# A change to a kernel

A Trainium2 kernel in raw Bass. Each change is traced through the code before it is run; then its result is given, and at the end why.

## The inputs

From the reference program:

~~~python
kernel_name = 'mk_macaron_d1_jaxref_r8_193f40'
~~~

The reference program's inputs, by name, type and shape:

~~~text
L0_attn_x: float32 [2, 1024, 512]
L0_attn_wq: float32 [512, 512]
L0_attn_wk: float32 [512, 512]
L0_attn_wv: float32 [512, 512]
L0_attn_wo: float32 [512, 512]
L0_ffn_w1: int32 [5504, 64]
L0_ffn_s1: float32 [11008]
L0_ffn_w2: int32 [5504, 64]
L0_ffn_s2: float32 [11008]
L0_ffn_w3: int32 [5504, 64]
L0_ffn_s3: float32 [11008]
~~~

## The kernel

This version passes the check below. Parts that the changes do not touch are left out, as marked.

~~~python
from contextlib import ExitStack
import numpy as np
import concourse.bass as bass
from concourse import mybir
F32 = mybir.dt.float32
F32R = mybir.dt.float32r
BF16 = mybir.dt.bfloat16
I32 = mybir.dt.int32
ALU = mybir.AluOpType
ACT = mybir.ActivationFunctionType
AX = mybir.AxisListType
P = 128
B, T, C = 2, 1024, 512
TOK = B * T
H, D = 32, 16
# ... lines 16 to 20 left out
TILES = TOK // P
CHUNK = 512
CT = CHUNK // P
# ... lines 24 to 28 left out
QT = T // P
ONES = D + 1
HALF = T // 2
# ... lines 32 to 39 left out
def weights_phase(nc, d, k):
# ... lines 41 to 45 left out
    RPP = 4 * HT
    R2 = HID * C // (2 * GROUP) // P
    BANKS = 6
    with ExitStack() as ctx:
        sb = lambda n, s, t: ctx.enter_context(nc.sbuf_tensor(n, s, t))
# ... lines 51 to 55 left out
        turned = [ctx.enter_context(nc.psum_tensor(f"wt{i}", [P, 4, P], F32)) for i in range(BANKS)]
# ... lines 57 to 70 left out
        x_in = [sem(f"w_x_in{i}") for i in range(2)]
# ... lines 72 to 75 left out
        def scaled_groups(w, s):
            rows = RPP if w < 2 else R2
            out = deq[w % 2][:, 0:rows, s, :]
            return out.bitcast(I32), scales[w][:, 0:rows, s:s + 1].broadcast_to([P, rows, GROUP]), out
        def source(w, g):
# ... lines 81 to 90 left out
        def bank(w, g):
            _, rows, cols = source(w, g)
            return turned[(w * HT + g) % BANKS][0:rows, :, 0:cols]
        with nc.Block() as block:
            @block.sync
            def _(sp):
# ... lines 97 to 120 left out
                for t in range(TILES):
                    if t >= 2:
                        sp.wait_ge(x_seen, t - 1)
                    sp.dma_start(xs[t % 2][:, :], d["x"][t * P:(t + 1) * P, :]).then_inc(x_in[t % 2], 16)
# ... lines 125 to 141 left out
            def _(dve):
# ... lines 143 to 156 left out
                def see():
                    t = seen[0]
                    if t < TILES:
                        dve.wait_ge(x_in[t % 2], 16 * (t // 2 + 1))
# ... lines 161 to 175 left out
                dve.wait_ge(x_seen, TILES)
# ... lines 177 to 182 left out
                    act.wait_ge(odd_bits_ok, w + 1)
                    bits, _, out = scaled_groups(w, 1)
                    nc.scalar.activation(out, bits, ACT.Copy).then_inc(odd_float_ok, 1)
                def high_parts(w):
                    for g in range(HT):
                        act.wait_ge(turned_ok, w * HT + g + 1)
                        nc.scalar.activation(target(w, g, packs[w][1]), bank(w, g), ACT.Copy).then_inc(high_ok, 1)
                to_float(0)
                to_float(1)
                high_parts(0)
                to_float(2)
                high_parts(1)
                high_parts(2)
                act.wait_ge(var_ok, 1)
                nc.scalar.activation(k.std[:, :], k.var[:, :], ACT.Sqrt).then_inc(std_ok, 1)
            @block.tensor
            def _(pe):
                pe.wait_ge(ident_ok, 1)
                for w in range(3):
                    pe.wait_ge(even_ok, w + 1)
                    pe.wait_ge(odd_ok, w + 1)
                    for g in range(HT):
                        n = w * HT + g
                        if n >= BANKS:
                            pe.wait_ge(low_ok, n - BANKS + 1)
                        blocks, rows, cols = source(w, g)
                        for b, blk in enumerate(blocks):
                            at = turned[n % BANKS][0:rows, b, 0:cols]
                            last = nc.tensor.transpose(at, blk, k.ident[0:blk.shape[0], 0:blk.shape[0]])
                        last.then_inc(turned_ok, 1)
def load_function_table(nc, k, function):
    nc.scalar.activation(k.table_out[:, :], k.table_in[:, :], function)
def layernorm_factors(nc, dve, k, step, var_ok, std_ok, tiles=range(TILES)):
    for t in tiles:
        last = nc.vector.bn_aggr(k.moments[:, t, :], k.stats[:, t, :])
    last.then_inc(step, 1)
    dve.wait_ge(step, 1)
    nc.vector.tensor_scalar(k.var[:, :], k.moments[:, :, 1], EPS, None, ALU.add).then_inc(var_ok, 1)
    nc.vector.tensor_copy(k.mean[:, :], k.moments[:, :, 0])
    dve.wait_ge(std_ok, 1)
    nc.vector.reciprocal(k.rstd[:, :], k.std[:, :]).then_inc(step, 1)
    dve.wait_ge(step, 2)
def ffn_phase(nc, k, src, dst, tag, stats):
    with ExitStack() as ctx:
        sb = lambda n, s, t: ctx.enter_context(nc.sbuf_tensor(tag + n, s, t))
        ps = lambda n, s: ctx.enter_context(nc.psum_tensor(tag + n, s, F32))
        sem = lambda n: ctx.enter_context(nc.semaphore(tag + n))
        xnh = sb("xnh", [P, KC, CHUNK], F32R)
        xnl = sb("xnl", [P, KC, CHUNK], F32R)
        gh = sb("gh", [P, HT, CHUNK], F32R)
        gl = sb("gl", [P, HT, CHUNK], F32R)
        xr = [sb(f"xr{i}", [P, C], F32) for i in range(2)]
        sa = [sb(f"sa{i}", [P, CHUNK], F32) for i in range(2)]
        g32 = [sb(f"g{i}", [P, CHUNK], F32) for i in range(2)]
        res = [sb(f"res{i}", [P, C], F32) for i in range(2)]
        pa = [ps(f"pa{i}", [P, CHUNK]) for i in range(2)]
        pb = [ps(f"pb{i}", [P, CHUNK]) for i in range(2)]
        pt = [ps(f"pt{i}", [P, KC, P]) for i in range(2)]
        py = [ps(f"py{i}", [P, C]) for i in range(2)]
        x_in = [sem(f"x_in{i}") for i in range(2)]
        xn_ok = sem("xn_ok")
        xt_ok = sem("xt_ok")
        xh_ok = sem("xh_ok")
        xl_ok = sem("xl_ok")
        ab_ok = sem("ab_ok")
        sa_ok = sem("sa_ok")
        g_ok = sem("g_ok")
        gh_ok = sem("gh_ok")
        gl_ok = sem("gl_ok")
        y_ok = sem("y_ok")
        r_in = [sem(f"r_in{i}") for i in range(2)]
        out_ok = sem("out_ok")
        stat_ok = sem("stat_ok")
        stored = [sem(f"stored{i}") for i in range(2)]
        step, var_ok, std_ok = sem("step"), sem("var_ok"), sem("std_ok")
        w2_moved = sem("w2_moved")
        def rows(n):
            return src[bass.ds((n & (TILES - 1)) * P, P), :] if not isinstance(n, int) else src[n * P:(n + 1) * P, :]
        with nc.Block() as block:
            @block.sync
# ... lines 263 to 272 stand in the diff
                    sp.dma_start(xr[t % 2][:, :], rows(c * CT + CT + t)).then_inc(x_in[t % 2], 16)
                def store(c, t):
                    wait_alone(sp, stat_ok, c * CT + t + 1, x_in[0], 16)
                    sp.dma_start(dst[bass.ds((c * CT + t) * P, P), :], res[t % 2][:, :]).then_inc(stored[t % 2], 16)
                def load_residual(c, t):
                    wait_alone(sp, stored[t % 2], c * 32 + (t // 2 + 1) * 16, x_in[0], 16)
                    sp.dma_start(res[t % 2][:, :], rows(c * CT + t + 2)).then_inc(r_in[t % 2], 16)
                with sp.Fori(0, NCH) as c:
                    load_next(c, 0)
                    load_next(c, 1)
                    load_next(c, 2)
                    store(c, 0)
                    load_residual(c, 0)
                    load_next(c, 3)
                    for t in range(1, CT):
                        store(c, t)
                        load_residual(c, t)
                for i in range(2):
                    sp.wait_ge(stored[i], 16 * TILES // 2)
                    sp.wait_ge(r_in[i], 16 * (TILES // 2 + 1))
# ... lines 293 to 302 stand in the diff
                    at = slice(t * P, (t + 1) * P)
                    nc.vector.tensor_tensor(xnl[:, :, at], pt[t % 2][:, :, :], xnh[:, :, at].bitcast(F32),
                                            ALU.subtract).then_inc(xl_ok, 1)
                for t in range(2):
                    normalise(t, t, 16)
# ... lines 308 to 314 stand in the diff
                        dve.wait_ge(sa_ok, c * HT + ht + 1)
                        if ht >= 2:
                            dve.wait_ge(gl_ok, c * HT + ht - 1)
                        nc.vector.tensor_tensor(g32[ht % 2][0:n, :], sa[ht % 2][0:n, :], pb[ht % 2][0:n, :],
                                                ALU.mult).then_inc(g_ok, 1)
                        if ht in (4, 6):
                            t = (ht - 4) // 2
                            normalise(c * CT + CT + t, t, c * 32 + 48)
                    for t in range(CT):
                        low_part(c * CT + CT + t, t)
                        if t < 2:
                            normalise(c * CT + CT + t + 2, t, c * 32 + 64)
                        dve.wait_ge(y_ok, c * CT + t + 1)
                        dve.wait_ge(r_in[t % 2], c * 32 + (t // 2 + 1) * 16)
                        nc.vector.scalar_tensor_tensor(out=res[t % 2][:, :], in0=py[t % 2][:, :], scalar=0.5,
                                                       in1=res[t % 2][:, :], op0=ALU.mult,
                                                       op1=ALU.add).then_inc(out_ok, 1)
                        dve.wait_ge(out_ok, c * CT + t + 1)
                        if stats:
                            nc.vector.bn_stats(k.stats[:, bass.ds(c * CT + t, 1), :].rearrange("p a s -> p (a s)"),
                                               res[t % 2][:, :]).then_inc(stat_ok, 1)
                        else:
                            dve.sem_inc(stat_ok, 1)
                if stats:
                    dve.wait_ge(stat_ok, TILES)
                    layernorm_factors(nc, dve, k, step, var_ok, std_ok)
            @block.scalar
            def _(act):
                def high_part(n, t):
                    act.wait_ge(xt_ok, n + 1)
                    if isinstance(n, int) and n >= 2:
                        act.wait_ge(xl_ok, n - 1)
                    nc.scalar.activation(xnh[:, :, t * P:(t + 1) * P], pt[t % 2][:, :, :], ACT.Copy).then_inc(xh_ok, 1)
                load_function_table(nc, k, ACT.Silu)
                for t in range(CT):
                    high_part(t, t)
                with act.Fori(0, NCH) as c:
                    for ht in range(HT):
                        n = hidden_rows(ht)
                        act.wait_ge(ab_ok, c * HT + ht + 1)
                        if ht >= 2:
                            act.wait_ge(g_ok, c * HT + ht - 1)
                        nc.scalar.activation(sa[ht % 2][0:n, :], pa[ht % 2][0:n, :], ACT.Silu).then_inc(sa_ok, 1)
                        act.wait_ge(g_ok, c * HT + ht + 1)
                        nc.scalar.activation(gh[0:n, ht, :], g32[ht % 2][0:n, :], ACT.Copy).then_inc(gh_ok, 1)
                    for t in range(CT):
                        high_part(c * CT + CT + t, t)
                if stats:
                    act.wait_ge(var_ok, 1)
                    nc.scalar.activation(k.std[:, :], k.var[:, :], ACT.Sqrt).then_inc(std_ok, 1)
            @block.gpsimd
            def _(pool):
                pool.wait_ge(xl_ok, CT)
                for part, far in zip((k.w2h, k.w2l), k.w2_parts):
                    for r, t in ((P, slice(0, HT - 1)), (HLAST, slice(HT - 1, HT))):
                        near, far_ = part[0:r, t, :].bitcast(F32), far[0:r, t, :]
                        to, from_ = (far_, near) if stats else (near, far_)
                        pool.dma_start(to, from_).then_inc(w2_moved, 16)
                with pool.Fori(0, NCH) as c:
                    for ht in range(HT):
                        n = hidden_rows(ht)
                        pool.wait_ge(gh_ok, c * HT + ht + 1)
                        nc.gpsimd.tensor_tensor(gl[0:n, ht, :], g32[ht % 2][0:n, :], gh[0:n, ht, :].bitcast(F32),
                                                ALU.subtract).then_inc(gl_ok, 1)
                pool.wait_ge(w2_moved, 64)
            @block.tensor
            def _(pe):
                def turn(n, t):
                    pe.wait_ge(xn_ok, n + 1)
                    if not isinstance(n, int) or n >= 2:
                        pe.wait_ge(xl_ok, n - 1)
                    for c4 in range(KC):
                        last = nc.tensor.transpose(pt[t % 2][:, c4, :], xr[t % 2][:, c4 * P:(c4 + 1) * P],
                                                   k.ident[:, :])
                    last.then_inc(xt_ok, 1)
                def product(out, wh, wl, ht):
                    n = hidden_rows(ht)
                    pairs = [(w[:, c4, ht * P:ht * P + n], x[:, c4, :])
                             for c4 in range(KC) for w, x in parts_of_product(wh, wl, xnh, xnl)]
                    for i, (w, x) in enumerate(pairs):
                        last = nc.tensor.matmul(out, w, x, start=i == 0, stop=i == len(pairs) - 1)
                    return last
                for t in range(CT):
                    turn(t, t)
                with pe.Fori(0, NCH) as c:
                    pe.wait_ge(xl_ok, c * CT + CT)
                    for ht in range(HT):
                        n = hidden_rows(ht)
                        if ht >= 2:
                            pe.wait_ge(g_ok, c * HT + ht - 1)
                        product(pa[ht % 2][0:n, :], k.w1h, k.w1l, ht)
                        product(pb[ht % 2][0:n, :], k.w3h, k.w3l, ht).then_inc(ab_ok, 1)
                    if not stats:
                        pe.wait_ge(w2_moved, 64)
                    for t in range(CT):
                        turn(c * CT + CT + t, t)
                        if t >= 2:
                            pe.wait_ge(out_ok, c * CT + t - 1)
                        for ht in range(HT):
# ... lines 414 to 416 left out
                            at = slice(t * P, (t + 1) * P)
                            for i, (g, w) in enumerate(parts_of_product(gh, gl, k.w2h, k.w2l)):
                                last = nc.tensor.matmul(py[t % 2][:, :], g[0:n, ht, at], w[0:n, ht, :],
# ... lines 420 to 455 left out
def qkv_phase(nc, d, k, src):
    with ExitStack() as ctx:
        sb = lambda n, s, t: ctx.enter_context(nc.sbuf_tensor(n, s, t))
# ... lines 459 to 461 left out
        xr = [sb(f"qxr{i}", [P, C], F32) for i in range(2)]
# ... lines 463 to 475 left out
        x_in = [sem(f"x_in{i}") for i in range(2)]
        xn_ok, xt_ok, xh_ok, xl_ok = sem("xn_ok"), sem("xt_ok"), sem("xh_ok"), sem("xl_ok")
# ... lines 478 to 488 left out
        def rows(n):
            return src[bass.ds((n & (TILES - 1)) * P, P), :] if not isinstance(n, int) else src[n * P:(n + 1) * P, :]
        with nc.Block() as block:
            @block.sync
            def _(sp):
                for w in range(2):
                    weights.load(sp, w)
                for t in range(2):
                    sp.dma_start(xr[t][:, :], rows(t)).then_inc(x_in[t], 16)
                for w in range(2, 4):
                    weights.load(sp, w)
                for b in range(B):
                    with sp.Fori(0, QT // 2) as j:
                        i = j + b * (QT // 2)
                        for s in range(2):
                            wait_alone(sp, xt_ok, 2 * i + s + 1, x_in[0], 16)
                            sp.dma_start(xr[s][:, :], rows(2 * i + s + 2)).then_inc(x_in[s], 16)
                            toks = bass.ds((2 * j + s) * P, P)
                            rowsb = slice(b * C, (b + 1) * C)
                            for m, (hi, lo) in enumerate(((k.qh, k.ql), (k.kh, k.kl))):
                                wait_alone(sp, th_ok[m], 2 * i + s + 1, x_in[0], 16)
                                sp.dma_start(hi[rowsb, toks].rearrange("(g p) q -> p g q", p=P),
                                             th[m][:, :, :].bitcast(F32)).then_inc(th_out[m], 16)
                                wait_alone(sp, tl_ok[m], 2 * i + s + 1, x_in[0], 16)
                                sp.dma_start(lo[rowsb, toks].rearrange("(g p) q -> p g q", p=P),
                                             tl[m][:, :, :].bitcast(F32)).then_inc(tl_out[m], 16)
                            wait_alone(sp, v_ok, 2 * i + s + 1, x_in[0], 16)
                            sp.dma_start(k.v[b * (H // 4):(b + 1) * (H // 4), toks, :].rearrange("a q c -> q a c"),
                                         va[:, :, :].rearrange("p (a h) c -> p a (h c)", h=4)).then_inc(v_out, 16)
                for m in range(2):
                    sp.wait_ge(th_out[m], 16 * TILES)
                    sp.wait_ge(tl_out[m], 16 * TILES)
                    sp.wait_ge(x_in[m], 16 * (TILES // 2 + 1))
                sp.wait_ge(v_out, 16 * TILES)
# ... lines 523 to 526 left out
            def _(dve):
                def normalise(n, s, count):
                    dve.wait_ge(x_in[s], count)
                    at = (n & (TILES - 1)) if not isinstance(n, int) else n
                    nc.vector.tensor_scalar(xr[s][:, :], xr[s][:, :], k.mean[:, bass.ds(at, 1)],
                                            k.rstd[:, bass.ds(at, 1)], ALU.subtract, ALU.mult).then_inc(xn_ok, 1)
# ... lines 533 to 536 left out
                def angles(n, s):
                    at = (n & (QT - 1)) if not isinstance(n, int) else n
                    nc.vector.tensor_copy(turn[s][:, :].unsqueeze(2), k.rope[:, :, bass.ds(at, 1)])
# ... lines 540 to 553 left out
                def tile(n, s, count, first=False):
# ... lines 555 to 557 left out
                    normalise(n + 2, s, count)
# ... lines 559 to 565 left out
                normalise(0, 0, 16)
                normalise(1, 1, 16)
# ... lines 568 to 573 left out
                with dve.Fori(1, TILES // 2) as i:
# ... lines 575 to 577 left out
            def _(act):
                def high_x(n, s):
                    act.wait_ge(xt_ok, n + 1)
# ... lines 581 to 596 left out
                    nc.scalar.activation(va[:, :, 0:D], pj[2][:, :].rearrange("p (h c) -> p h c", c=D),
                                         ACT.Copy).then_inc(v_ok, 1)
                    for m in range(2):
                        act.wait_ge(rt_ok[m], n + 1)
                        if not first:
                            act.wait_ge(th_out[m], 16 * n)
                        nc.scalar.activation(th[m][:, :, :], pr[m][:, :, :], ACT.Copy).then_inc(th_ok[m], 1)
                for w in range(3):
                    weights.high_parts(act, w)
                high_x(0, 0)
                weights.high_parts(act, 3)
                act.wait_ge(ones_ok, 1)
                tile(0, 0, True)
                tile(1, 1)
                with act.Fori(1, TILES // 2) as i:
                    for s in range(2):
                        tile(2 * i + s, s)
            @block.tensor
            def _(pe):
                def turn_x(n, s):
                    pe.wait_ge(xn_ok, n + 1)
                    for c4 in range(KC):
                        last = nc.tensor.transpose(pt[:, c4, :], xr[s][:, c4 * P:(c4 + 1) * P], k.ident[:, :])
                    last.then_inc(xt_ok, 1)
                def project(m, s):
                    pairs = [(x[:, c4, :], w[:, c4, :]) for c4 in range(KC)
                             for x, w in parts_of_product(xh[s], xl[s], *parts[m])]
                    for i, (x, w) in enumerate(pairs):
                        last = nc.tensor.matmul(pj[m][:, :], x, w, start=i == 0, stop=i == len(pairs) - 1)
                    last.then_inc(pj_ok[m], 1)
                def tile(n, s, first=False):
                    pe.wait_ge(xl_ok, n + 1)
                    if not first:
                        pe.wait_ge(rope_ok[0], n)
                    project(0, s)
                    turn_x(n + 1, 1 - s)
                    if not first:
                        pe.wait_ge(rope_ok[1], n)
                    project(1, s)
                    if not first:
                        pe.wait_ge(v_ok, n)
                    project(2, s)
                    for m in range(2):
                        pe.wait_ge(rope_ok[m], n + 1)
                        if not first:
                            pe.wait_ge(tl_ok[m], n)
                        for c4 in range(KC):
                            last = nc.tensor.transpose(pr[m][:, c4, :], roped[m][:, c4 * P:(c4 + 1) * P],
                                                       k.ident[:, :])
                        last.then_inc(rt_ok[m], 1)
                for w in range(3):
                    weights.transpose(pe, w)
                turn_x(0, 0)
                weights.transpose(pe, 3)
                pe.wait_ge(weights.low, 4 * KC)
                tile(0, 0, True)
                tile(1, 1)
                with pe.Fori(1, TILES // 2) as i:
                    for s in range(2):
                        tile(2 * i + s, s)
HQ = QT // 2
PARTS = 4
MROW = P - 2
def score_units():
    units = [(1,)]
    for i in range(QT):
        for half in range(i // HQ + 1):
            width = min(HALF, (i + 1) * P - half * HALF)
            together = HALF // width
            for h in range(0, 4, together):
                units.append((i, half, range(h, min(h + together, 4)), width))
    first = 1 + sum(1 for u in units[1:] if u[0] < HQ)
    units.insert(first + 3, (0,))
    return units
def attention_steps():
    return [(half, j, max(half * HALF, j * P)) for half in range(2) for j in range(HQ * (half + 1))]
def attention_phase(nc, k):
    UNITS, STEPS = score_units(), attention_steps()
    NU, NS = len(UNITS), len(STEPS)
    A_UNITS = 1 + sum(1 for u in UNITS if len(u) > 1 and u[0] < HQ)
    BATCH = 1
    AHEAD = 1
    RING = 2
    FIXED = 4000
    assert RING >= AHEAD + BATCH and NS % RING == 0 and HQ % BATCH == 0
    LOADS = 2 * PARTS
    with ExitStack() as ctx:
        sb = lambda n, s, t: ctx.enter_context(nc.sbuf_tensor("a_" + n, s, t))
        ps = lambda n, s: ctx.enter_context(nc.psum_tensor("a_" + n, s, F32))
        sem = lambda n: ctx.enter_context(nc.semaphore("a_" + n))
        qs = [sb(f"qs{i}", [P, 2, 4, HALF], F32R) for i in range(2)]
        ks = [sb(f"ks{i}", [P, 2, 4, HALF], F32R) for i in range(2)]
        vq = [sb(f"vq{i}", [P, QT, 4, ONES], F32) for i in range(2)]
        pr = [sb(f"probs{i}", [P, 4, HALF], F32) for i in range(RING)]
        osb = [sb(f"osb{i}", [P, HALF], F32) for i in range(2)]
        mx = [sb(f"rowmax{i}", [P, P], F32) for i in range(2)]
        by_half = [sb(f"max_half{i}", [P, 4 * HQ], F32) for i in range(2)]
        mh = [sb(f"mh{i}", [4 * HQ, P], F32R) for i in range(2)]
        ml = [sb(f"ml{i}", [4 * HQ, P], F32R) for i in range(2)]
        mask = sb("mask", [P, P], BF16)
        mask_t = sb("mask_t", [P, P], BF16)
        identb = sb("identb", [P, P], BF16)
        psc = [ps(f"psc{i}", [P, HALF]) for i in range(3)]
        pst = [ps(f"pst{i}", [P, 2, HALF]) for i in range(2)]
        po = ps("po", [P, HALF])
        const_z, const_ok = sem("const_z"), sem("const_ok")
        clear_ok, clear2_ok = sem("clear_ok"), sem("clear2_ok")
        qk_in = [[sem(f"qk_in{i}{half}") for half in range(2)] for i in range(2)]
        v_in = [sem(f"v_in{i}") for i in range(2)]
        sc_ok = sem("sc_ok")
        mx_ok = sem("mx_ok")
        mxb_ok = sem("mxb_ok")
        mstep = sem("mstep")
        m_in = [sem(f"m_in{i}") for i in range(2)]
        st_ok = sem("st_ok")
        ex_ok = sem("ex_ok")
        pv_ok = sem("pv_ok")
        o_ok = sem("o_ok")
        o_out = [sem(f"o_out{i}") for i in range(2)]
        sums = sb("sums", [2 * H, HALF], F32)
        sums_in, inverted, inv_out = sem("sums_in"), sem("inverted"), sem("inv_out")
        osb_ok = sem("osb_ok")
        def quads(eng):
            with eng.Fori(0, QUADS // 2 - 1) as it:
                yield 2 * it, 0
                yield 2 * it + 1, 1
            yield QUADS - 2, 0
            yield QUADS - 1, 1
        def more(q, ahead):
            return not isinstance(q, int) or q + ahead < QUADS
        def loaded(q, s, dmas):
            return (q - s) * (8 * dmas) + 16 * dmas
        def two_heads(pair, width):
            flat = pst[pair][:, :, :].rearrange("p x w -> p (x w)")
            step = width if 2 * width <= HALF else HALF
            return flat[:, 0:2 * step].rearrange("p (x w) -> p x w", w=step)[:, :, 0:width]
        weights = [(half + 1) * HALF - q0 + FIXED for half, j, q0 in (STEPS[AHEAD:] + STEPS[:AHEAD]) for _ in range(2)]
        issued = [0] + [round(NU * sum(weights[1:i + 1]) / sum(weights[1:])) for i in range(1, 2 * NS)]
        with nc.Block() as block:
            @block.sync
            def _(sp):
                def load(q, s, half):
                    at = slice(half * HALF, (half + 1) * HALF)
                    for stack, scratches in ((qs[s], (k.qh, k.qh, k.ql, k.ql)), (ks[s], (k.kh, k.kl, k.kh, k.kl))):
                        for part, scratch in enumerate(scratches):
                            src = scratch[bass.ds(q * (4 * D), 4 * D), at].rearrange("(h d) t -> d h t", d=D)
                            sp.dma_start(stack[part * D:(part + 1) * D, half, :, :].bitcast(F32), src
                                         ).then_inc(qk_in[s][half], 16)
                def put_max(q, s, half):
                    sp.wait_ge(mx_ok, (q + half) * NU + UNITS.index((half,)) + 1)
                    for x, m in enumerate((mh[half], ml[half])):
                        sp.dma_start(qs[s][MROW + x:MROW + x + 1, half, :, :].rearrange("o h t -> o (h t)").bitcast(F32),
                                     m[:, :].bitcast(F32)).then_inc(m_in[half], 16)
                for half in range(2):
                    load(0, 0, half)
                for half in range(2):
                    load(1, 1, half)
                sp.wait_ge(clear_ok, 4)
                sp.wait_ge(clear2_ok, 2)
                put_max(0, 0, 0)
                for q, s in quads(sp):
                    if not more(q, 2) and s == 0:
                        for half in range(2):
                            sp.wait_ge(o_out[half], 16 * (QUADS // 2 + 1))
                        move_sums(sp, k, sums, 0, True, sums_in)
                    put_max(q, s, 1)
                    if more(q, 1):
# ... lines 764 to 775 left out
            def _(pool):
                def load_v(q, s):
                    pool.dma_start(vq[s][:, :, :, :].rearrange("p j h c -> p j (h c)"),
                                   k.v[bass.ds(q, 1), :, :].rearrange("o (j p) c -> p (o j) c", p=P)
# ... lines 780 to 798 left out
                for q, s in quads(pool):
                    for half in range(2):
                        wait_alone(pool, o_ok, 2 * q + half + 2, const_ok, 3)
                        pool.dma_start(k.o[bass.ds(q * P, P), half * HALF:(half + 1) * HALF],
# ... lines 803 to 876 left out
            def _(pe):
# ... lines 878 to 880 left out
                def unit(u, q, s):
# ... lines 882 to 897 left out
                    for x, h in enumerate(heads):
                        last = nc.tensor.matmul(out[:, x, :], qs[s][0:MROW, i // HQ, h, bass.ts(i % HQ, P)],
# ... lines 900 to 904 left out
                def scores(n, q, s, pair):
# ... lines 906 to 913 left out
                    for x in range(2):
                        h = 2 * pair + x
                        last = nc.tensor.matmul(out[:, x, :], ks[s][0:P, j // HQ, h, bass.ts(j % HQ, P)],
# ... lines 917 to 966 left out
def move_sums(sp, k, sums, b, load, done):
    rows = slice(b * (H // 4), (b + 1) * (H // 4))
    for x in range(2):
        at = slice(x * HALF, (x + 1) * HALF)
        on_chip = sums[x * H:(x + 1) * H, :]
        if load:
            o4 = k.o.rearrange("(q h r) t -> q h r t", h=4, r=32)
            sp.dma_start(on_chip, o4[rows, :, D, at].rearrange("q h t -> (q h) t")).then_inc(done, 16)
        else:
            sp.dma_start(k.inverse[rows, :, at].rearrange("q h t -> (q h) t"), on_chip).then_inc(done, 16)
def project_phase(nc, d, k, src, dst):
    with ExitStack() as ctx:
        sb = lambda n, s, t: ctx.enter_context(nc.sbuf_tensor("o_" + n, s, t))
        ps = lambda n, s: ctx.enter_context(nc.psum_tensor("o_" + n, s, F32))
        sem = lambda n: ctx.enter_context(nc.semaphore("o_" + n))
        W = 2 * P
        NB = TOK // W
        L = 2 * W
        NL = T // L
        sums = sb("sums", [2 * H, HALF], F32)
        on = [sb(f"on{i}", [P, KC, L], F32) for i in range(2)]
# ... lines 988 to 990 left out
        R = 4
        res = sb("res", [P, TILES, C], F32)
        py = [ps(f"py{i}", [P, C]) for i in range(4)]
# ... lines 994 to 997 left out
        r_in = [sem(f"r_in{i}") for i in range(TILES // R)]
# ... lines 999 to 1001 left out
        with nc.Block() as block:
            @block.sync
            def _(sp):
                for n in range(B * NL):
                    b, at = n // NL, slice(n % NL * L, (n % NL + 1) * L)
# ... lines 1007 to 1013 left out
                    for g in range(KC):
                        q = b * (H // 4) + 2 * g
                        sp.dma_start(on[s][:, g, :], o4[q:q + 2, :, 0:D, at].rearrange("q h r t -> (q h) r t")
                                     ).then_inc(o_in[s], 16)
                        sp.dma_start(sm[s][:, g, :], k.inverse[q:q + 2, :, at].rearrange("q h t -> (q h) t")
# ... lines 1019 to 1022 left out
            def _(pool):
                for n in range(NB):
                    if n % 2 == 0:
                        pool.wait_ge(o_in[n // 2 % 2], 16 * 2 * KC * (n // 4 + 1))
                    s, at = n // 2 % 2, slice(n % 2 * W, (n % 2 + 1) * W)
                    nc.gpsimd.tensor_tensor(on[s][:, :, at], on[s][:, :, at], sm[s][:, :, at], ALU.mult).then_inc(norm_ok, 1)
            @block.vector
            def _(dve):
# ... lines 1031 to 1038 left out
                for n in range(NB):
                    for t in range(2):
                        m = 2 * n + t
                        dve.wait_ge(y_ok, m + 1)
                        dve.wait_ge(r_in[m // R], 16)
                        nc.vector.tensor_tensor(res[:, m, :], res[:, m, :], py[m % 4][:, :],
# ... lines 1045 to 1048 left out
                        nc.vector.bn_stats(k.stats[:, m, :], res[:, m, :]).then_inc(stat_ok, 1)
# ... lines 1050 to 1052 left out
                dve.wait_ge(stat_ok, TILES)
                layernorm_factors(nc, dve, k, step, var_ok, std_ok, [TILES - 1])
            @block.scalar
            def _(act):
                load_function_table(nc, k, ACT.Sqrt)
                def rows(x, m, n):
                    return x[m * P:(m + n) * P, :].rearrange("(t p) c -> p t c", p=P)
                def load_residual(i):
                    act.dma_start(res[:, R * i:R * (i + 1), :], rows(src, R * i, R)).then_inc(r_in[i], 16)
# ... lines 1062 to 1070 left out
                for n in range(NB):
                    if n + 2 < NB:
                        high_part(n + 2)
                    if n + 1 < TILES // R:
                        load_residual(n + 1)
                    for m in (2 * n, 2 * n + 1):
                        act.wait_ge(stat_ok, m + 1)
                        act.dma_start(rows(dst, m, 1), res[:, m:m + 1, :]).then_inc(stored, 16)
                act.wait_ge(var_ok, 1)
                nc.scalar.activation(k.std[:, :], k.var[:, :], ACT.Sqrt).then_inc(std_ok, 1)
                act.wait_ge(stored, 16 * TILES)
            @block.tensor
            def _(pe):
                for m in range(TILES):
# ... lines 1085 to 1095 left out
def build(nc, d, out):
# ... lines 1097 to 1105 left out
    with ExitStack() as ctx:
        sb = lambda n, s, t: ctx.enter_context(nc.sbuf_tensor(n, s, t))
# ... lines 1108 to 1110 left out
        k.stats = sb("stats", [P, TILES, 6], F32)
        k.moments = sb("moments", [P, TILES, 2], F32)
        k.mean, k.var = sb("mean", [P, TILES], F32), sb("var", [P, TILES], F32)
        k.std, k.rstd = sb("std", [P, TILES], F32), sb("rstd", [P, TILES], F32)
# ... lines 1115 to 1149 left out
~~~

## The check

Each version is built for the chip and then run in the instruction-level simulator with its race detector on. The run must end, and the outputs must be finite and agree with the reference within bounds. A version can fail by a data race, a semaphore race, a deadlock, NaN or inf, wrong values, a read of memory that it has not written, or a refusal by the build. The simulator fills memory that was never written with NaN and refuses most reads of bytes that still belong to an earlier tile. The race detector takes semaphore waits and drains, with what follows from them, as order. Queue order serves between TensorE's matmuls and transposes, except in the row-tile case below; on another engine it does not order a compute instruction's write after an earlier compute instruction's read, whatever the distance. It also counts as data races, when nothing orders them, two engines on one PSUM bank and 32-partition quadrant, reads included; two matmuls from different row tiles of one tiling mode into one bank and quadrant; and two Pool instructions in which different Q7 cores both read or both write the same 16 partitions, the cores being counted from each operand's start partition. A wait on an engine's compute instruction covers its earlier compute instructions. Most reads of SBUF or PSUM bytes last written under another tensor's name are refused, padding included.

## Change 1, to the kernel above

~~~diff
--- before.py
+++ after.py
@@ -263,10 +263,10 @@
             def _(sp):
                 for t in range(2):
                     sp.dma_start(xr[t][:, :], rows(t)).then_inc(x_in[t], 16)
-                for t in range(2, CT):
-                    sp.wait_ge(xt_ok, t - 1)
-                    sp.dma_start(xr[t % 2][:, :], rows(t)).then_inc(x_in[t % 2], 16)
                 for t in range(2):
+                    sp.dma_start(res[t][:, :], rows(t + 2)).then_inc(x_in[t], 16)
+                for t in range(2):
+                    sp.wait_ge(xn_ok, t + 3)
                     sp.dma_start(res[t][:, :], rows(t)).then_inc(r_in[t], 16)
                 def load_next(c, t):
                     wait_alone(sp, xt_ok, c * CT + CT + t - 1, x_in[0], 16)
@@ -293,10 +293,10 @@
                     sp.wait_ge(x_in[i], 16 * (TILES + CT) // 2)
             @block.vector
             def _(dve):
-                def normalise(n, t, k_in):
+                def normalise(n, t, k_in, source=xr):
                     dve.wait_ge(x_in[t % 2], k_in)
                     at = (n & (TILES - 1)) if not isinstance(n, int) else n
-                    nc.vector.tensor_scalar(xr[t % 2][:, :], xr[t % 2][:, :], k.mean[:, bass.ds(at, 1)],
+                    nc.vector.tensor_scalar(xr[t % 2][:, :], source[t % 2][:, :], k.mean[:, bass.ds(at, 1)],
                                             k.rstd[:, bass.ds(at, 1)], ALU.subtract, ALU.mult).then_inc(xn_ok, 1)
                 def low_part(n, t):
                     dve.wait_ge(xh_ok, n + 1)
@@ -308,7 +308,7 @@
                 for t in range(CT):
                     low_part(t, t)
                     if t < 2:
-                        normalise(t + 2, t, 32)
+                        normalise(t + 2, t, 32, res)
                 with dve.Fori(0, NCH) as c:
                     for ht in range(HT):
                         n = hidden_rows(ht)
~~~

### Trace

1. The diff, in order.
 - Hunk 1 (SP prologue): the loads of rows 2 and 3 into `xr[t % 2]`, each behind `sp.wait_ge(xt_ok, t - 1)`, go. Instead rows 2 and 3 go into `res[0]`, `res[1]` with no wait, incrementing `x_in[t]`. The residual loads of rows 0 and 1 into `res[t]` gain `sp.wait_ge(xn_ok, t + 3)`.
 - Hunk 2 (DVE): `normalise` takes `source=xr`; its input becomes `source[t % 2]`, its output stays `xr[t % 2]`.
 - Hunk 3 (DVE): tiles 2 and 3 call `normalise(t + 2, t, 32, res)`.

2. Operands. `res` and `xr` are both `[P, C]` F32 in SBUF, all 128 partitions, so `tensor_scalar` stays legal and in0 starts in the same quadrant. There is no new allocation. The bytes of `res[t]` are written by the new DMA under the name `res`, so no unwritten read arises if the wait really covers that DMA.

3. Counts on `x_in[0]`. The prologue gives 16 (`xr[0]`) + 16 (`res[0]`) = 32. The loop adds two loads per chunk over four chunks, 128. The total is 160, and the tail waits for `16 * (TILES + CT) // 2` = 16 * 20 // 2 = 160. The printed waits inside the loop use `c * 32 + 48` and `c * 32 + 64`, which match 48 and 64 for c = 0. `r_in` is unchanged at 16 per slot before the loop.

4. Removed wait `xt_ok`: does tile 2's `normalise` overwrite `xr[0]` while tile 0 is still being transposed? Previously the reload of `xr[0]` followed `xt_ok >= 1`. Now `normalise(2, 0, 32, res)` writes `xr[0]` after `low_part(0, 0)`, which does `dve.wait_ge(xh_ok, n + 1)` = 1. `xh_ok` 1 comes from `high_part(0, 0)`, which waited for `xt_ok >= 1`, the last transpose of tile 0. Tile 3 follows through `xh_ok >= 2` likewise. This is ordered.

5. Reuse of `res`: does the residual load overwrite `res[0]` while DVE reads it? The calls increment `xn_ok` in the order tiles 0, 1, 2, 3, so 3 is reached when tile 2's `normalise` has completed, and 4 for tile 3. The SP waits are t + 3 = 3 and 4. The read is over before the write, and that same chain puts the first DMA into `res[0]` before the second, provided DVE's wait for 32 covers it; 32 is the full sum of both DMAs on `x_in[0]`, so it does.

6. Is there a cycle? SP waits for `xn_ok` 3, which needs `x_in[0]` 32 (both DMAs already issued) and `xh_ok` 1, which needs `xt_ok` 1, which needs `xn_ok` 1. PE's `turn(2, 0)` waits for `xn_ok` 3 and `xl_ok` 1, both supplied by DVE. Nothing here depends on the later residual load. The first `load_next(0, 0)` waits for `xt_ok` 3, tile 2 transposed, which safely precedes its overwrite of `xr[0]`.

7. The first `normalise` calls are left as `normalise(t, t, 16)`. For t = 0 that is `dve.wait_ge(x_in[0], 16)`. Which increments can meet it? SP issues, with no wait between them, `xr[0]` → `x_in[0]`, `xr[1]` → `x_in[1]`, `res[0]` → `x_in[0]`, `res[1]` → `x_in[1]`. Two DMAs are thus in flight on `x_in[0]`, and the wait asks for only half of their sum. In the old code the second increment followed `xt_ok >= 1`, which follows the passing of that wait, so only the first load could supply the 16.

8. Does the order on the SP queue rescue it? The Trainium skill's page on DMA says that completion is not FIFO per issuing engine, and that when two DMAs in flight share a semaphore a wait for the first's count can be filled by the second's early engine completions. So 16 on `x_in[0]` may come partly from `res[0]`, while `xr[0]` is still landing. The same holds for `x_in[1]`. `normalise(0, 0, 16)` would then read and rewrite `xr[0]` against its load.

9. How it would be met: the wait for 16 can be satisfied by different increments, unordered with it. This stands on every schedule as an ordering fact, even if the simulated data happens to land in order. The unordered access to `xr[0]` is its consequence, so a report of a data race is the nearest alternative.

10. Weighing: steps 2 to 6 close, covering the reuse of `res`, the overwrite of `xr` and the totals. Step 7 is a fault at the phase's first DVE wait, with no printed line to close it. The forecast is a semaphore race on `x_in[0]` or `x_in[1]`, ahead of a data race on `xr`.

Verdict before the run: it fails with a semaphore race (chance of passing: 6 in 100).

### Result

The version failed with a semaphore race.

~~~text
SemaphoreRace: DVE (I-673) waits for semaphore $122 f1_x_in0 >= 16, which can be met by SP (I-519) (incremented it to 16) and also by SP (I-521) (incremented it to 32): on hardware the wait may pass after either.
~~~

## Trying a fix

Steps 7 and 8 found this fault. The wait `normalise(0, 0, 16)` is on `f1_x_in0`; I-519 and I-521 fit the `xr[0]` and `res[0]` loads. Counting the early `res` loads on `r_in` separates them.

~~~diff
--- before.py
+++ after.py
@@ -265,5 +265,5 @@
                     sp.dma_start(xr[t][:, :], rows(t)).then_inc(x_in[t], 16)
                 for t in range(2):
-                    sp.dma_start(res[t][:, :], rows(t + 2)).then_inc(x_in[t], 16)
+                    sp.dma_start(res[t][:, :], rows(t + 2)).then_inc(r_in[t], 16)
                 for t in range(2):
                     sp.wait_ge(xn_ok, t + 3)
@@ -290,10 +290,10 @@
                 for i in range(2):
                     sp.wait_ge(stored[i], 16 * TILES // 2)
-                    sp.wait_ge(r_in[i], 16 * (TILES // 2 + 1))
-                    sp.wait_ge(x_in[i], 16 * (TILES + CT) // 2)
+                    sp.wait_ge(r_in[i], 16 * (TILES // 2 + 2))
+                    sp.wait_ge(x_in[i], 16 * (TILES // 2 + 1))
             @block.vector
             def _(dve):
-                def normalise(n, t, k_in, source=xr):
-                    dve.wait_ge(x_in[t % 2], k_in)
+                def normalise(n, t, k_in, source=xr, arrived=x_in):
+                    dve.wait_ge(arrived[t % 2], k_in)
                     at = (n & (TILES - 1)) if not isinstance(n, int) else n
                     nc.vector.tensor_scalar(xr[t % 2][:, :], source[t % 2][:, :], k.mean[:, bass.ds(at, 1)],
@@ -309,5 +309,5 @@
                     low_part(t, t)
                     if t < 2:
-                        normalise(t + 2, t, 32, res)
+                        normalise(t + 2, t, 16, res, r_in)
                 with dve.Fori(0, NCH) as c:
                     for ht in range(HT):
@@ -320,11 +320,11 @@
                         if ht in (4, 6):
                             t = (ht - 4) // 2
-                            normalise(c * CT + CT + t, t, c * 32 + 48)
+                            normalise(c * CT + CT + t, t, c * 32 + 32)
                     for t in range(CT):
                         low_part(c * CT + CT + t, t)
                         if t < 2:
-                            normalise(c * CT + CT + t + 2, t, c * 32 + 64)
+                            normalise(c * CT + CT + t + 2, t, c * 32 + 48)
                         dve.wait_ge(y_ok, c * CT + t + 1)
-                        dve.wait_ge(r_in[t % 2], c * 32 + (t // 2 + 1) * 16)
+                        dve.wait_ge(r_in[t % 2], c * 32 + (t // 2 + 2) * 16)
                         nc.vector.scalar_tensor_tensor(out=res[t % 2][:, :], in0=py[t % 2][:, :], scalar=0.5,
                                                        in1=res[t % 2][:, :], op0=ALU.mult,
~~~

Each `x_in` slot now starts with one load, and its next increment follows `xt_ok` 3 or 4. On `r_in`, the residual load follows `xn_ok` 3 or 4, hence the DVE wait for 16. The new risk is counting: eight loop loads per slot bring `x_in` to 144 and `r_in` to 160, matching both tails; the loop waits shift by 16 down and up respectively. A left-out dependence is the remaining doubt, and it weighs little. Chance of passing: 90 in 100.

The patched version passed the check.

The run confirms that the patched version passes; it was not run on a chip. The patch cures the fault: each count of 16 now has one source, and `x_in[1]` is mended with `x_in[0]`. It gives up no part of the change, since rows 2 and 3 still load into `res` with no wait. That the loop's first increment of each `x_in` slot follows `xt_ok` 3 or 4 rests on the left-out body of `wait_alone`, read here from the arguments of the call.

## Why change 1 failed

The message itself gives the deciding rule: a wait that either of two increments may meet is a race. The Trainium skill's DMA page agrees: two DMAs in flight on one semaphore can fill each other's count. By that page a chip is harmed too, since `xr[0]` may be read while partly stale; not run. Before the change, `sp.wait_ge(xt_ok, t - 1)` held the second increment until after that wait had passed.

The trace in hindsight. Step 7 decided it, and step 8 gave the rule that the queue does not order completions. The totals in step 3 recount: 32 before the loop plus 128 in it is 160, while the patched version has 144 on `x_in` and 160 on `r_in`. Step 6's `xt_ok` 3 is right for `c * CT + CT + t - 1` at c = 0, t = 0. The result settles the doubt in steps 9 and 10, whether the report would be a semaphore race or a data race on `xr`. It named a wait on `x_in[0]`; `x_in[1]` had the same pattern, likely the same fault. The overwrite of `xr` (step 4) and the reuse of `res` (step 5), closed there, stand in the patched version too, with tiles 2 and 3 now waiting for 16 on `r_in` instead of 32 on `x_in`.

To carry over. When a prefetch is moved ahead of a wait but keeps its old semaphore, check whether an earlier load on that semaphore is still in flight while a wait asks for less than the sum of both. The removed wait may have been what gave each count a single source.
